# A change to a kernel

A Trainium2 kernel in raw Bass. Each change is traced through the code before it is run; then its result is given, and at the end why.

## The inputs

From the reference program:

~~~python
kernel_name = 'mk_cond_seq_d4_seqx_r4_9f18e1'
~~~

The reference program's inputs, by name, type and shape:

~~~text
x: float32 [4, 512, 512]
itok_B_17_1546: int32 [4]
itok_B_1_2: int32 [4]
_lenS: int32 [4]
L0_cond_Wq: float32 [512, 512]
L0_cond_Wk: float32 [512, 512]
L0_cond_Wv: float32 [512, 512]
L0_cond_Wp: float32 [512, 512]
L0_cond_bp: float32 [512]
L0_cond_cW1: float32 [512, 2048]
L0_cond_cb1: float32 [2048]
L0_cond_cW2: float32 [2048, 512]
L0_cond_cb2: float32 [512]
L0_cond_mW1: float32 [1024, 2048]
L0_cond_mb1: float32 [2048]
L0_cond_mW2: float32 [2048, 512]
L0_cond_mb2: float32 [512]
L1_cond_W_down: float32 [3, 512, 256]
L1_cond_b_down: float32 [3, 256]
L1_cond_W_up: float32 [3, 256, 512]
L1_cond_b_up: float32 [3, 512]
L1_cond_ln_w: float32 [3, 512]
L1_cond_ln_b: float32 [3, 512]
L2_cond_W_down: float32 [3, 512, 256]
L2_cond_b_down: float32 [3, 256]
L2_cond_W_up: float32 [3, 256, 512]
L2_cond_b_up: float32 [3, 512]
L2_cond_gamma: float32 [3, 512]
L2_cond_beta: float32 [3, 512]
L3_cond_W_down: float32 [3, 512, 256]
L3_cond_b_down: float32 [3, 256]
L3_cond_W_up: float32 [3, 256, 512]
L3_cond_b_up: float32 [3, 512]
L3_cond_gamma: float32 [3, 512]
L3_cond_beta: float32 [3, 512]
~~~

## The kernel

This version passes the check below. Parts that the changes do not touch are left out, as marked.

~~~python
from contextlib import ExitStack
import concourse.bass as bass
from concourse import mybir
F32 = mybir.dt.float32
F32R = mybir.dt.float32r
I32 = mybir.dt.int32
ALU = mybir.AluOpType
ACT = mybir.ActivationFunctionType
AX = mybir.AxisListType
P = 128
B = 4
S = 512
V = 512
# ... lines 14 to 17 left out
DT = V // P
MT = KB // P
HT = H // P
SCALE = V ** -0.5
# ... lines 22 to 26 left out
PSLOT = 3
# ... lines 28 to 30 left out
PAIRS = B // 2
QL = HT // 2
QC = 2
NCHUNK = 2 * QL // QC
NCH = PAIRS * NCHUNK
PROD = 7
# ... lines 37 to 43 stand in the diff
AHEAD = 5
RING = 6
NRAW = 3
# ... lines 47 to 54 left out
def aop_at(ci, q):
    p, l, c = chunk_of(ci)
    j = QC * c + q
    return p * AOP + (PROD * QL + 2 * PROD * j if l else PROD * j)
# ... lines 59 to 61 left out
    j, pos = divmod(r - l * PROD * QL, PROD * (l + 1))
    return (p * NCHUNK + l * (NCHUNK // 2) + j // QC, j % QC) + LAYER_STEPS[l][pos]
def used_after(ci, q, prod):
    return aop_at(ci, q) + LAST_OF[chunk_of(ci)[1]][prod] + 1
# ... lines 66 to 71 left out
def build(nc, wts, xin, bias_in, codes_in, experts_in, up_w, dn_w, wdu_all, pp_all, gb_all,
          bup_all, out):
    ctx = ExitStack()
    with ctx:
        base = -(-nc.sbuf_base // 64) * 64
        def at(name, kib, shape, dt=F32):
            return nc.alloc_sbuf_tensor_at(name, shape, dt, offset=base + int(kib * KiB))
        def sem(name):
            return ctx.enter_context(nc.semaphore(name))
# ... lines 81 to 86 left out
        uT = at("uT", 112, [P, 2, DT, S], F32R)
        v_n = at("v_n", 128, [P, 2, DT, V], F32R)
        pT = at("pT", 144, [P, 2, DT, S], F32R)
        wp_s = at("wp_s", 144, [P, 2, DT, V], F32R)
        wq_raw, wk_raw, wv_raw, wp_raw = (at(f"w{n}_raw", 112 + 8 * i, [P, DT, V]) for i, n in enumerate("qkvp"))
        res = at("res", 160, [P, B, DT, S])
# ... lines 93 to 102 stand in the diff
        g_hl = [at(f"g_hl{i}", 144 + 4 * i, [P, 2, S], F32R) for i in range(GHL)]
        u_t, v_t, w_t = (at(n, k, [P, S]) for n, k in (("u_t", 156), ("v_t", 158), ("w_t", 204)))
# ... lines 105 to 111 stand in the diff
        yf = [at(f"yf{i}", 192 + 2 * i, [P, S]) for i in range(DT)]
        wu = [at(f"wu{i}", 88 + 8 * i, [P, 2, MT, V], F32R) for i in range(2)]
        z = [at("z0", 104, [P, DT, V]), at("z1", 136, [P, DT, V])]
        h_hl = [at(f"h_hl{i}", 112 + 8 * i, [P, 2, MT, S], F32R) for i in range(2)]
# ... lines 116 to 141 left out
        feat_i = at("feat_i", 206.5 + 0.875 + 2 / 32, [P, DT], I32)
# ... lines 143 to 148 stand in the diff
        UP = bank[0:DT]
# ... lines 150 to 155 left out
        def f(ap):
            return ap.bitcast(F32)
# ... lines 158 to 174 left out
        dve_done = sem("dve_done")
# ... lines 176 to 185 left out
        t_sum = [sem(f"operand_sums_ready_{i}") for i in range(4)]
        op_hi = [sem(f"operand_hi_done_{i}") for i in range(4)]
        op_lo = [sem(f"operand_lo_done_{i}") for i in range(4)]
        s_astore = sem("second_pair_operands_stored")
        s_aload = [sem(f"second_pair_operand_landed_{i}") for i in range(PROD)]
# ... lines 191 to 193 left out
        aop_lo = sem("weight_operand_lo_done")
        aop_used = sem("weight_operand_used")
# ... lines 196 to 204 left out
        d_evac = sem("down_bank_added")
        s_xs = [sem(f"x_of_pair_landed_{i}") for i in range(PAIRS)]
        y0_sum = sem("y0_summed")
# ... lines 208 to 213 stand in the diff
        t_bc = [sem(f"unit_rows_landed_{i}") for i in range(2)]
# ... lines 215 to 217 left out
        t_y0hi = sem("y0_hi_done")
        t_y0lo = sem("y0_lo_done")
# ... lines 220 to 242 left out
        LOW, HIGH = 0, DT
        J_G, J_U0, J_VP, J_S0 = (DT * i for i in range(4))
        J_LOOP = 4 * DT
        JV, JPV, JU, JS = (J_LOOP + DT * i for i in (0, 2, 3, 4))
        JPT = JV + DT - 1
        PER = 5 * DT
        J_V3 = J_LOOP + (B - 1) * PER
        J_PT3 = J_V3 + DT - 1
        J_PV3 = J_V3 + 2 * DT
        def act_count(n):
            return n - DT * sum(b * PER + JPV + DT <= n for b in range(B))
        def src_pair(pair, y, n):
            return res[:, 2 * pair + n, 2 * y:2 * y + 2, :]
        def aop_src(n):
            ci, q, prod, part = aop_place(n)
            piece = piece_at(ci, q) + part
# ... lines 259 to 263 left out
        def y_ready(u, d):
            if u < 11:
                return t_yf, u * DT + d + 1
            by_act, by_dve = LAST_BY
# ... lines 268 to 277 stand in the diff
            for k in range(DT):
                for i, w in enumerate((wq_raw, wk_raw)):
                    sp.dma_start(w[:, k, :], wts[2 + i, :, k, :]).then_inc(s_wqk[i][k], 16)
            sp.dma_start(res[:, 0, :, :], xin[0]).then_inc(s_x, 16)
            for i, w in enumerate((wv_raw, wp_raw)):
# ... lines 283 to 314 left out
            def raw_piece(n):
                if n >= NRAW:
                    sp.wait_ge(sums_done, 4 * (n - NRAW) + 4)
                    sp.wait_ge(aop_lo, raw_done(n - NRAW)[0] + 1)
                sp.dma_start(rawp[n % NRAW][:, :, :].rearrange("p a n -> p (a n)"), up_w[n % PPIECE]).then_inc(s_raw[n % NRAW], 16)
            def down_weights(t):
# ... lines 321 to 326 stand in the diff
                p, l, c = chunk_of(ci)
# ... lines 328 to 333 left out
                while ci + 1 < NCH and issued < piece_at(ci + 1, 0) + NRAW and issued < PAIRS * PPIECE:
# ... lines 335 to 354 stand in the diff
                if u >= 2:
# ... lines 356 to 358 left out
            def unit_up(u):
                b = u % B
                if u >= 2:
                    sp.wait_ge(t_up, (u - 1) * DT)
                sp.dma_start(f(wu[u % 2][:, :, :, :]),
                             split_sets[bass.ds(u // B * EXPERTS + ex[b], 1), DT * KB // PC:NPC].rearrange("o c p e n -> p e (o c) n")).then_inc(t_wu[u % 2], 16)
# ... lines 365 to 374 left out
                sp.dma_start(bc[b % 2][:, 1, :], beta_bup[bass.ds(row, 1)].to_broadcast([P, V])).then_inc(t_bc[b % 2], 16)
# ... lines 376 to 393 stand in the diff
            unit_rows(1, 0, 1)
# ... lines 395 to 412 left out
        def _(pe):
# ... lines 414 to 482 left out
            def up_rows_ready(ci, q, prod, part):
                p, l, c = chunk_of(ci)
# ... lines 485 to 491 stand in the diff
                    pe.wait_ge(s_aload[prod], 16)
            def up_quad(ci, q):
                l = chunk_of(ci)[1]
                for pos, (prod, part) in enumerate(LAYER_STEPS[l]):
                    n = aop_at(ci, q) + pos
                    up_bank_free(ci, q, prod, part)
                    up_rows_ready(ci, q, prod, part)
                    pe.wait_ge(aop_lo, n + 1)
                    ops = c_ops if part else a_ops
# ... lines 501 to 507 stand in the diff
                Q = QC * ci + q
# ... lines 509 to 523 left out
            for ci in range(NCH):
# ... lines 525 to 527 left out
            def y0_to_rows(b):
# ... lines 529 to 535 stand in the diff
                    if b == 1:
# ... lines 537 to 543 left out
            def t_down_mm(u, b):
                pe.wait_ge(t_wd[u % 2], 16 * (u // 2 + 1))
                for m in range(MT):
                    if u < 2:
                        pe.wait_ge(d_evac, 8 * (NCH - 1) + DT + u * MT + m + 1)
                    elif u == 2:
                        pe.wait_ge(t_hf, (u - 2) * MT + m + 1)
# ... lines 551 to 558 stand in the diff
                                  lambda e: yT[b][:, e, k, :], k == 0, k == DT - 1)
# ... lines 560 to 609 left out
        def _(act):
            def hi_jobs(n, group, dst, scale=None, after=None, tiles=range(DT)):
                for m in tiles:
                    act.wait_ge(bank_full, n + (m + 1))
                    if scale is None:
                        nc.scalar.copy(dst(m), bank[group + m]).then_inc(act_done, 1)
                    else:
                        nc.scalar.activation(dst(m), bank[group + m], ACT.Identity, scale=scale).then_inc(act_done, 1)
                    if after is not None:
                        after(m)
# ... lines 620 to 632 left out
            def n_s(seq, m):
                return seq * DT + (m + 1)
            def attention_hi(s, i, after_sum=0, after_lo=0):
                if after_sum:
                    act.wait_ge(t_sum[s], after_sum)
                if after_lo:
# ... lines 639 to 645 stand in the diff
                    nc.scalar.copy(w[:, 0, k, :], raw_w[:, k, :]).then_inc(qk_hi, 1)
            x_hi_parts(0)
            hi_jobs(J_G, HIGH, lambda m: g_w[:, 0, m, :])
            for i, (w, raw_w) in enumerate(((wvT, wv_raw), (wp_s, wp_raw))):
                act.wait_ge(s_w[i], 16)
                nc.scalar.copy(w[:, 0, :, :], raw_w[:, :, :]).then_inc(s_whi[i], 1)
# ... lines 652 to 655 left out
            exp_jobs(0, LOW)
            for b in range(B - 1):
                n = b * PER
# ... lines 659 to 685 stand in the diff
                ci, q, prod, part = aop_place(n)
                piece = piece_at(ci, q) + part
                if prod in (P1, P2, P4):
                    act.wait_ge(s_raw[piece % NRAW], 16 * (piece // NRAW + 1))
                else:
                    act.wait_ge(sums_done, 4 * piece + {P5: 1, P6: 2, P7: 3, P3: 4}[prod])
# ... lines 692 to 694 left out
            def gelu(ci, q, what):
                p, l, c = chunk_of(ci)
                Q = QC * ci + q
                row, seq = {C11: (0, 0), C12: (0, 1), C21: (1, 0), C22: (1, 1)}[what]
# ... lines 699 to 722 left out
            def g_hi(ci, d):
                t = DSTEP * ci + d
                k, seq = divmod(d, 2)
                q, row = divmod(k, 2)
                act.wait_ge(gelu_done, 4 * (QC * ci + q) + {(0, 0): C11, (0, 1): C12, (1, 0): C21, (1, 1): C22}[row, seq] + 1)
                if t >= GHL:
# ... lines 729 to 747 stand in the diff
                weight_hi(n)
            for ci in range(NCH):
                p, l, c = chunk_of(ci)
                for q in range(QC):
                    for pos in range(len(LAYER_STEPS[l])):
# ... lines 753 to 755 left out
                        if pos == G12_AT[l] and q == 1:
                            gelu(ci, 0, C12)
                        if pos == G22_AT[l]:
                            gelu(ci, q, C22)
                        if pos == G11_AT[l]:
# ... lines 761 to 781 stand in the diff
                            at_ = PRE_AT[l].index(pos)
# ... lines 783 to 786 left out
                for d in range(DSTEP):
# ... lines 788 to 790 left out
                        g_hi(ci, d + 2)
# ... lines 792 to 808 stand in the diff
                    act.wait_ge(t_nmr, nmr_count(u, i))
                    nc.scalar.activation(z[u % 2][:, i, :], z[u % 2][:, i, :], ACT.Identity,
                                         scale=rstd[:, u % 2, i:i + 1], bias=nmr[:, u % 2, i:i + 1]).then_inc(t_zn, 1)
# ... lines 812 to 824 left out
            def y_scale(u, tiles=range(DT)):
                for d in tiles:
# ... lines 827 to 829 left out
                    dst = yf[d][:, :] if u < 8 else res[:, u % B, d, :]
                    nc.scalar.activation(dst, tr_bank(u, d), ACT.Identity,
                                         scale=pp[:, u % B, d:d + 1], bias=pp[:, u % B, 4 + d:5 + d]).then_inc(t_yf, 1)
                if u < 8:
# ... lines 834 to 849 stand in the diff
            y_scale(10)
# ... lines 851 to 853 left out
        def _(dve):
            def lo_jobs(n, group, tile, scale=None, tiles=range(DT), after=None):
                for m in tiles:
                    dve.wait_ge(act_done, act_count(n + (m + 1)))
                    if scale is None:
                        nc.vector.tensor_tensor(tile[:, 1, m, :], bank[group + m], f(tile[:, 0, m, :]), ALU.subtract).then_inc(dve_done, 1)
                    else:
                        nc.vector.scalar_tensor_tensor(out=tile[:, 1, m, :], in0=bank[group + m], scalar=scale, in1=f(tile[:, 0, m, :]),
                                                       op0=ALU.mult, op1=ALU.subtract).then_inc(dve_done, 1)
                    if after is not None:
                        after(m)
# ... lines 865 to 868 left out
            def softmax_jobs(n, seq):
                for m in range(DT):
                    dve.wait_ge(bank_full, n + (m + 1))
                    nc.vector.reduce_max(rowmax[:, m:m + 1], bank[LOW + m], AX.X).then_inc(s_rmax, 1)
                    dve.wait_ge(s_rmax, seq * DT + (m + 1))
                    nc.vector.tensor_scalar(negmax[:, m:m + 1], rowmax[:, m:m + 1], -1.0, None, ALU.mult).then_inc(s_nmax, 1)
                for m in range(DT):
                    dve.wait_ge(act_done, act_count(n + (m + 1)))
# ... lines 877 to 898 stand in the diff
                    dve.wait_ge(t_sum[s], 2)
# ... lines 900 to 906 stand in the diff
                nc.vector.tensor_tensor(w[:, 1, n // 2, :], raw_w[:, n // 2, :], f(w[:, 0, n // 2, :]), ALU.subtract).then_inc(qk_split, 1)
            x_lo_parts(0)
            lo_jobs(J_G, HIGH, g_w)
            for i, (w, raw_w) in enumerate(((wvT, wv_raw), (wp_s, wp_raw))):
                dve.wait_ge(s_whi[i], 1)
                nc.vector.tensor_tensor(w[:, 1, :, :], raw_w[:, :, :], f(w[:, 0, :, :]), ALU.subtract).then_inc(s_wsplit[i], 1)
# ... lines 913 to 921 left out
            for b in range(B):
                nc.vector.scalar_tensor_tensor(out=cbias[:, b, :], in0=feat_f, scalar=codes_f[:, b:b + 1], in1=cb2,
                                               op0=ALU.is_equal, op1=ALU.add).then_inc(s_cbias, 1)
            lo_jobs(J_VP, HIGH, vp_w)
# ... lines 926 to 953 stand in the diff
                dve.wait_ge(aop_hi, n + 1)
                nc.vector.tensor_tensor(ring[n % RING][:, 1, :], aop_src(n), f(ring[n % RING][:, 0, :]), ALU.subtract).then_inc(aop_lo, 1)
# ... lines 956 to 980 left out
            def g_lo(ci, d):
                t = DSTEP * ci + d
                k, seq = divmod(d, 2)
                q, row = divmod(k, 2)
                dve.wait_ge(g_hi_done, t + 1)
                nc.vector.tensor_tensor(g_hl[t % GHL][:, 1, :], g[:, q, 2 * row + seq, :], f(g_hl[t % GHL][:, 0, :]), ALU.subtract).then_inc(g_lo_done, 1)
            def down_add(ci, seq):
                p, l, c = chunk_of(ci)
# ... lines 989 to 997 stand in the diff
                    if l == 1 and c == 0:
                        nc.vector.scalar_tensor_tensor(out=dst, in0=bank[4 * seq + m], scalar=mb2[:, m:m + 1], in1=dst,
                                                       op0=ALU.add, op1=ALU.add).then_inc(d_evac, 1)
                    else:
                        nc.vector.tensor_tensor(dst, bank[4 * seq + m], dst, ALU.add).then_inc(d_evac, 1)
# ... lines 1003 to 1033 stand in the diff
            for ci in range(NCH):
                p, l, c = chunk_of(ci)
                for q in range(QC):
                    for pos in range(len(LAYER_STEPS[l])):
# ... lines 1038 to 1042 left out
                        if pos == W_AT[l]:
                            combine_w(ci, q)
                        if pos == C22_AT[l]:
# ... lines 1046 to 1068 stand in the diff
                            weight_lo(n + AHEAD)
                        if q == 1 and pos in PRE_AT[l]:
                            at_ = PRE_AT[l].index(pos)
# ... lines 1072 to 1075 left out
                for d in range(DSTEP):
                    if d == 0:
                        combine_12(ci, 1)
                    if 1 <= d and d + 2 < DSTEP:
# ... lines 1080 to 1098 stand in the diff
            def factors(u, k, n):
# ... lines 1100 to 1141 left out
            def y_lo(u):
                for d in range(DT):
                    dve.wait_ge(t_yhi, u * DT + d + 1)
                    nc.vector.tensor_tensor(yT[u % B][:, 1, d, :], yf[d][:, :], f(yT[u % B][:, 0, d, :]), ALU.subtract).then_inc(t_ylo, 1)
            def out_scale(u):
                for d in LAST_BY[1]:
# ... lines 1148 to 1163 stand in the diff
                    y0_rows(s + 1)
# ... lines 1165 to 1169 left out
        def _(pool):
# ... lines 1171 to 1185 left out
            def weight_sums(n):
                src, dst = rawp[n % NRAW], asum[n % 2]
                pool.wait_ge(s_raw[n % NRAW], 16 * (n // NRAW + 1))
                if n >= 2:
                    pool.wait_ge(aop_lo, raw_done(n - 2)[1] + 1)
                nc.gpsimd.tensor_tensor(dst[:, 0, :], src[:, 2, :], src[:, 3, :], ALU.add).then_inc(sums_done, 1)
                pool.wait_ge(sums_done, 4 * n + 1)
                nc.gpsimd.tensor_tensor(dst[:, 1, :], dst[:, 0, :], src[:, 0, :], ALU.subtract).then_inc(sums_done, 1)
# ... lines 1194 to 1205 stand in the diff
                i2 = u % 2
# ... lines 1207 to 1260 left out
    args.append(nc.dram_tensor(_OUT, (B, P, DT, S), F32, kind="ExternalOutput").ap())
# ... lines 1262 to 1265 left out
~~~

## The check

Each version is built for the chip and then run in the instruction-level simulator with its race detector on. The run must end, and the outputs must be finite and agree with the reference within bounds. A version can fail by a data race, a semaphore race, a deadlock, NaN or inf, wrong values, a read of memory that it has not written, or a refusal by the build. The simulator fills memory that was never written with NaN and refuses most reads of bytes that still belong to an earlier tile.

## Change 1, to the kernel above

~~~diff
--- before.py
+++ after.py
@@ -37,7 +37,8 @@
 P1, P6, P7, P5, P2, P4, P3 = range(PROD)
 BANK_OF = (0, 1, 2, 3, 0, 2, 3)
 LAYER_STEPS = (tuple((i, 0) for i in range(PROD)),
-               tuple((i, e) for e in range(2) for i in range(4)) + tuple((i, e) for i in range(4, PROD) for e in range(2)))
+               tuple((i, 0) for i in (P1, P6, P7, P5)) + tuple((i, 1) for i in (P1, P7, P5, P6))
+               + tuple((i, e) for i in (P2, P4, P3) for e in range(2)))
 LAST_OF = tuple(tuple(max(n for n, (j, _) in enumerate(steps) if j == i) for i in range(PROD)) for steps in LAYER_STEPS)
 AOP = QL * PROD * 3
 PPIECE = 3 * QL
@@ -93,10 +94,10 @@
         probs = at("probs", 192, [P, DT, S])
         prep = [at(f"prep{i}", k, [P, 2, PC]) for i, k in enumerate((56, 60, 200))]
         bsum = [at(f"bsum{i}", 192 + 2 * i, [P, V]) for i in range(2)]
-        a_ops = at("a_ops", 0, [P, PROD, 2, 2, S], F32R)
+        a_ops = [at(f"a_op{i}", 8 * i, [P, 2, 2, S], F32R) for i in range(PROD)]
         a_t3, a_t4 = (at(f"a_t{3 + i}", 8 * P4 + 4 * i, [P, 2, S]) for i in range(2))
-        c_ops = at("c_ops", 56, [P, PROD, 2, 2, S], F32R)
-        c_t3, c_t4 = (at(f"c_t{3 + i}", 56 + 8 * P4 + 4 * i, [P, 2, S]) for i in range(2))
+        c_ops = [at(f"c_op{i}", 56 + 8 * k, [P, 2, 2, S], F32R) for i, k in enumerate((1, 0, 3, 4, 2, 5, 6))]
+        c_t3, c_t4 = (at(f"c_t{3 + i}", 96 + 4 * i, [P, 2, S]) for i in range(2))
         asum = [at(f"asum{i}", 112 + 4 * i, [P, 4, 2 * P]) for i in range(2)]
         w_hl = [at(f"w_hl{i}", 120 + 4 * i, [P, 2, V], F32R) for i in range(2)]
         g = at("g", 128, [P, QC, 4, S])
@@ -105,7 +106,8 @@
         rawp = [at(f"rawp{i}", 160 + 4 * i, [P, 4, 2 * P]) for i in range(NRAW)]
         wraw = [at(f"wraw{i}", 172 + 2 * i, [P, V]) for i in range(2)]
         ring = [at(f"ring{i}", 192 + 2 * i, [P, 2, 2 * P], F32R) for i in range(RING)]
-        xs = [at(f"xs{i}", k, [P, 2, DT, S]) for i, k in enumerate((56, 48))]
+        xs = [at(f"xs{i}", k, [P, 2, DT, S]) for i, k in enumerate((56, 32))]
+        y0_hl = at("y0_hl", 72, [P, 2, 2, DT, S], F32R)
         yT = [at(f"yT{b}", 16 * b, [P, 2, DT, S], F32R) for b in range(B)]
         wd = [at(f"wd{i}", 64 + 8 * i, [P, 2, DT, KB], F32R) for i in range(2)]
         bup0 = at("bup0", 80, [P, B, V])
@@ -143,6 +145,7 @@
         wdu_split = nc.dram_tensor("wdu_split", (NPIECE, P, 2, PC), F32).ap()
         beta_bup = nc.dram_tensor("beta_bup", ((LAYERS - 1) * EXPERTS, V), F32).ap()
         y0_dram = nc.dram_tensor("y0_spill", (P, 2, DT, S), F32).ap()
+        y0_split = nc.dram_tensor("y0_split", (2, P, 2, DT, S), F32).ap()
         aop_dram = nc.dram_tensor("second_pair_operands", (PROD, P, 2, 2, S), F32).ap()
         psum = ctx.enter_context(nc.psum_tensor("psum", [P, BANKS, 512], F32))
         bank = [psum[:, i, :] for i in range(BANKS)]
@@ -208,6 +211,11 @@
         y0_done = sem("y0_done")
         s_spill = sem("y0_stored")
         s_y0in = [sem(f"y0_landed_{i}") for i in range(2)]
+        y0_hi_done = sem("first_pair_y0_hi_done")
+        y0_lo_done = sem("first_pair_y0_lo_done")
+        s_y0split = sem("first_pair_y0_split_stored")
+        s_yTin = [sem(f"y0_split_landed_{i}") for i in range(2)]
+        x_added = sem("x_of_second_pair_added")
         t_wd = [sem(f"down_weights_landed_{i}") for i in range(2)]
         t_wu = [sem(f"up_weights_landed_{i}") for i in range(2)]
         t_pp = [sem(f"unit_columns_landed_{i}") for i in range(B)]
@@ -268,10 +276,12 @@
             return (t_yf, u * DT + by_act.index(d) + 1) if d in by_act else (t_yv, by_dve.index(d) + 1)
         FINE = 10
         LAST_BY = (0, 2), (1, 3)
-        U_AT, V_AT, W_AT, C22_AT, C21_AT = (1, 5), (2, 6), (3, 7), (4, 8), (6, 12)
-        G12_AT, G22_AT, G11_AT, G21_AT = (1, 1), (5, 9), (5, 10), (6, 13)
+        U_AT, V_AT, W_AT, C22_AT, C21_AT = (1, 5), (2, 8), (3, 8), (4, 9), (6, 12)
+        G12_AT, G22_AT, G11_AT, G21_AT = (1, 1), (5, 10), (5, 11), (6, 13)
         PRE_AT = ((2, 3, 4, 5, 6), (4, 6, 8, 10, 12))
         C22, C11, C21, C12 = range(4)
+        A_ORDER = (P1, P3, P2, P7, P5, P6, P4), (P1, P2, P3, P7, P5, P6, P4)
+        C_ORDER = (P1, P7, P5, P6, P2, P4, P3)
         block = ctx.enter_context(nc.Block())
         @block.sync
         def _(sp):
@@ -321,6 +331,10 @@
                 if t >= 2:
                     sp.wait_ge(w_lo_done, t - 1)
                 sp.dma_start(wraw[t % 2][:, :], dn_w[t % (2 * HT)]).then_inc(s_wraw[t % 2], 16)
+            def next_a_operand(ci, i):
+                sp.wait_ge(s_astore, 16 * PROD)
+                sp.wait_ge(aop_used, aop_at(ci, 1) + LAYER_STEPS[1].index((i, 0)) + 1)
+                sp.dma_start(f(a_ops[i][:, :, :, :]), aop_dram[i]).then_inc(s_aload[i], 16)
             sp.wait_ge(op_lo[0], PROD)
             issued = 0
             for ci in range(NCH):
@@ -335,20 +349,30 @@
                     raw_piece(issued)
                     issued += 1
                 down_weights(4 * ci + 2)
+                if ci == NCHUNK - 1:
+                    for i in (P1, P6, P7, P5):
+                        next_a_operand(ci, i)
+                if ci == NCH - 1:
+                    for b in range(2):
+                        sp.wait_ge(aop_used, aop_at(ci, 1) + 2 + 2 * b)
+                        sp.dma_start(f(yT[b][:, :, :, :]), y0_split[b]).then_inc(s_yTin[b], 16)
                 down_weights(4 * ci + 3)
-                if ci == 0:
+                if 1 <= ci < 4:
                     sp.wait_ge(op_lo[1], PROD)
-                    for i in range(PROD):
-                        sp.dma_start(aop_dram[i], f(c_ops[:, i, :, :, :])).then_inc(s_astore, 16)
+                    for i in ((0, 1, 2), (3, 4), (5, 6))[ci - 1]:
+                        sp.dma_start(aop_dram[i], f(c_ops[i][:, :, :, :])).then_inc(s_astore, 16)
                 if ci == NCHUNK - 1:
-                    sp.wait_ge(s_astore, 16 * PROD)
-                    sp.wait_ge(aop_used, AOP)
-                    for i in range(PROD):
-                        sp.dma_start(f(a_ops[:, i, :, :, :]), aop_dram[i]).then_inc(s_aload[i], 16)
+                    for i in (P2, P4, P3):
+                        next_a_operand(ci, i)
+                    sp.wait_ge(aop_used, used_after(ci, 1, P6))
                     sp.dma_start(xs[0][:, :, :, :], xin[0:2].rearrange("b p k n -> p b k n")).then_inc(s_xs[0], 16)
-                if ci == NCHUNK:
+                if ci == NCHUNK + 1:
                     sp.wait_ge(y0_done, 2)
-                    sp.dma_start(y0_dram, res[:, 2:4, :, :]).then_inc(s_spill, 16)
+                    sp.dma_start(y0_dram, xs[0][:, :, :, :]).then_inc(s_spill, 16)
+                if ci == NCHUNK + 3:
+                    sp.wait_ge(y0_lo_done, DT)
+                    sp.dma_start(y0_split.rearrange("b p e k n -> p b e (k n)"),
+                                 f(y0_hl[:, :, :, :, :].rearrange("p b e k n -> p b e (k n)"))).then_inc(s_y0split, 16)
             split_sets = wdu_split.rearrange("(s c) p e n -> s c p e n", c=NPC)
             def unit_down(u):
                 b = u % B
@@ -376,18 +400,19 @@
             for i in range(PSLOT):
                 sp.wait_ge(p_free[i], 16 * (NPIECE // PSLOT + 1))
             sp.wait_ge(s_bsum_out, 16)
-            sp.wait_ge(s_spill, 16)
-            sp.wait_ge(aop_used, PAIRS * AOP)
+            sp.wait_ge(aop_lo, PAIRS * AOP)
+            sp.wait_ge(aop_used, aop_at(NCH - 1, 1) + LAYER_STEPS[1].index((P4, 0)) + 1)
+            sp.dma_start(xs[1][:, :, :, :], xin[2:4].rearrange("b p k n -> p b k n")).then_inc(s_xs[1], 16)
             sp.dma_start(res[:, 0, :, :], y0_dram[:, 0]).then_inc(s_y0in[0], 16)
             unit_down(0)
             for b in range(B):
                 sp.dma_start(bup0[:, b, :], bup_all[bass.ds(ex[b], 1)].to_broadcast([P, V])).then_inc(t_bup0, 16)
                 unit_columns(b, 0, b)
+            sp.wait_ge(aop_used, PAIRS * AOP)
+            unit_up(0)
             sp.wait_ge(w_lo_done, 4 * NCH)
             sp.dma_start(res[:, 1, :, :], y0_dram[:, 1]).then_inc(s_y0in[1], 16)
             unit_down(1)
-            unit_up(0)
-            sp.dma_start(xs[1][:, :, :, :], xin[2:4].rearrange("b p k n -> p b k n")).then_inc(s_xs[1], 16)
             unit_up(1)
             sp.wait_ge(d_used, 4 * DSTEP * NCH)
             unit_rows(0, 0, 0)
@@ -485,7 +510,7 @@
                 if c or q:
                     return
                 if part:
-                    pe.wait_ge(op_lo[2 + p], prod + 1)
+                    pe.wait_ge(op_lo[2 + p], C_ORDER.index(prod) + 1)
                 elif l == 0 and p == 0:
                     pe.wait_ge(op_lo[0], PROD)
                 elif l == 0:
@@ -501,7 +526,7 @@
                     for kk in range(2):
                         ins = mm3(bank[4 * q + BANK_OF[prod]],
                                   lambda e: ring[n % RING][:, e, kk * P:(kk + 1) * P],
-                                  lambda e: ops[:, prod, e, kk, :],
+                                  lambda e: ops[prod][:, e, kk, :],
                                   prod <= P5 and part == 0 and kk == 0, part == l and kk == 1, skip=prod > P5)
                     ins.then_inc(aop_used, 1)
             def down_bank_free(ci, q, m):
@@ -529,7 +554,7 @@
                 if b < 2:
                     pe.wait_ge(s_y0in[b], 16)
                 else:
-                    pe.wait_ge(y0_done, b + 1)
+                    pe.wait_ge(y0_done, 2 + DT * (b - 1))
                 for i in range(DT):
                     if b == 0:
                         pe.wait_ge(d_evac, 8 * (NCH - 1) + i + 1)
@@ -551,8 +576,10 @@
                     else:
                         pe.wait_ge(t_yf, (u - 3) * DT + m + 1)
                     for k in range(DT):
-                        if m == 0 and u < B:
-                            pe.wait_ge(t_y0lo, u * DT + (k + 1))
+                        if m == 0 and u < 2:
+                            pe.wait_ge(s_yTin[u], 16)
+                        elif m == 0 and u < B:
+                            pe.wait_ge(t_y0lo, (u - 2) * DT + (k + 1))
                         elif m == 0:
                             pe.wait_ge(t_ylo, (u - B) * DT + (k + 1))
                         ins = mm3(down_bank(u, m), lambda e: wd[b % 2][:, e, k, m * P:(m + 1) * P],
@@ -639,7 +666,7 @@
                     act.wait_ge(op_lo[s], after_lo)
                 src = (src_pair(s, 0, 0), src_pair(s, 0, 0), (a_t3, c_t3)[s][:, :, :], src_pair(s, 0, 1),
                        src_pair(s, 1, 0), (a_t4, c_t4)[s][:, :, :], src_pair(s, 1, 1))[i]
-                nc.scalar.copy((a_ops, c_ops)[s][:, i, 0, :, :], src).then_inc(op_hi[s], 1)
+                nc.scalar.copy((a_ops, c_ops)[s][i][:, 0, :, :], src).then_inc(op_hi[s], 1)
             for k in range(DT):
                 for i, (w, raw_w) in enumerate(((wqT, wq_raw), (wkT, wk_raw))):
                     act.wait_ge(s_wqk[i][k], 16)
@@ -659,27 +686,34 @@
                 def piece(c, m):
                     if m < PSLOT:
                         piece_hi(b + 1, c + m)
-                def first_pair_rows(m):
-                    if b == 2 and m < 3:
+                def after_v(m):
+                    piece(0, m)
+                    if b == 2:
                         if m == 0:
                             act.wait_ge(dve_done, PER + JPV + DT)
                         attention_hi(0, (P1, P3, P2)[m])
-                    elif b == 2:
-                        attention_hi(0, P7, after_sum=1)
-                hi_jobs(n + JV, LOW, lambda m: v_n[:, 0, m, :], after=lambda m: piece(0, m), tiles=(0, 1, 2))
-                hi_jobs(n + JPT, HIGH, lambda m: pT[:, 0, m, :], after=first_pair_rows)
+                def after_u(m):
+                    piece(2 * PSLOT, m)
+                    if b == 2 and m == 0:
+                        attention_hi(0, P4, after_sum=4, after_lo=PROD - 1)
+                hi_jobs(n + JV, LOW, lambda m: v_n[:, 0, m, :], after=after_v, tiles=(0, 1, 2))
+                hi_jobs(n + JPT, HIGH, lambda m: pT[:, 0, m, :])
                 hi_jobs(n + JV + DT, LOW, lambda m: v_n[:, 0, m, :], tiles=(3,))
-                if b == 2:
-                    attention_hi(0, P5, after_sum=2)
                 x_hi_parts(b + 1)
                 for m in range(PSLOT):
                     piece(PSLOT, m)
                 if b == 2:
+                    attention_hi(0, P7, after_sum=1)
+                    attention_hi(0, P5, after_sum=2)
                     attention_hi(0, P6, after_sum=3)
-                    attention_hi(0, P4, after_sum=4, after_lo=PROD - 1)
-                hi_jobs(n + JU, HIGH, lambda m: uT[:, 0, m, :], scale=SCALE, after=lambda m: piece(2 * PSLOT, m))
+                hi_jobs(n + JU, HIGH, lambda m: uT[:, 0, m, :], scale=SCALE, after=after_u)
                 exp_jobs(b + 1, LOW)
-            hi_jobs(J_V3, LOW, lambda m: v_n[:, 0, m, :], tiles=(0, 1, 2))
+            def second_pair_direct(m):
+                if m == 0:
+                    act.wait_ge(dve_done, 2 * PER + JPV + DT)
+                if m < 2:
+                    attention_hi(1, (P1, P2)[m])
+            hi_jobs(J_V3, LOW, lambda m: v_n[:, 0, m, :], tiles=(0, 1, 2), after=second_pair_direct)
             hi_jobs(J_PT3, HIGH, lambda m: pT[:, 0, m, :])
             hi_jobs(J_V3 + DT, LOW, lambda m: v_n[:, 0, m, :], tiles=(3,))
             def weight_hi(n):
@@ -729,19 +763,23 @@
                     act.wait_ge(d_used, 4 * (t - GHL + 1))
                 nc.scalar.copy(g_hl[t % GHL][:, 0, :], g[:, q, 2 * row + seq, :]).then_inc(g_hi_done, 1)
             def layer_hi(p, i):
-                if i == 0:
+                if i == P1:
                     act.wait_ge(d_evac, 8 * (p * NCHUNK + 3) + 2)
                     if p == 0:
                         act.wait_ge(s_astore, 16 * PROD)
                     else:
-                        act.wait_ge(y0_done, 2)
+                        act.wait_ge(s_spill, 16)
+                        act.wait_ge(s_y0split, 16)
                 if i in (P6, P7, P5, P4):
-                    act.wait_ge(t_sum[2 + p], {P5: 1, P6: 2, P7: 3, P4: 4}[i])
+                    act.wait_ge(t_sum[2 + p], {P7: 1, P5: 2, P6: 3, P4: 4}[i])
                 if i == P4:
-                    act.wait_ge(op_lo[2 + p], P7 + 1)
+                    act.wait_ge(op_lo[2 + p], C_ORDER.index(P7) + 1)
                 src = (src_pair(1, 0, 0), g[:, 1, 2:4, :], c_t3[:, :, :], g[:, 1, 0:2, :],
                        src_pair(1, 1, 0), c_t4[:, :, :], src_pair(1, 1, 1))[i]
-                nc.scalar.copy(c_ops[:, i, 0, :, :], src).then_inc(op_hi[2 + p], 1)
+                nc.scalar.copy(c_ops[i][:, 0, :, :], src).then_inc(op_hi[2 + p], 1)
+            def first_pair_y0_hi(seq, h):
+                act.wait_ge(y0_done, seq + 1)
+                nc.scalar.copy(y0_hl[:, seq, 0, 2 * h:2 * h + 2, :], xs[0][:, seq, 2 * h:2 * h + 2, :]).then_inc(y0_hi_done, 1)
             act.wait_ge(bank_full, J_PT3 + DT)
             act.wait_ge(p_free[2], 16 * (NPIECE // PSLOT + 1))
             for n in range(AHEAD):
@@ -761,21 +799,21 @@
                             gelu(ci, q, C11)
                         if pos == G21_AT[l]:
                             gelu(ci, q, C21)
-                        if ci == 0 and q == 0 and pos == 1:
+                        if ci == 0 and q == 0 and pos == 3:
                             act.wait_ge(dve_done, J_PV3 + DT)
+                            attention_hi(1, P3)
+                        if ci == 0 and q == 1 and pos == 0:
                             for i in range(2):
                                 act.wait_ge(p_free[i], 16 * (NPIECE // PSLOT + 1))
-                            attention_hi(1, P1)
-                        if ci == 0 and q == 0 and pos == 4:
-                            attention_hi(1, P3)
-                        if ci == 0 and q == 1 and pos == 0:
-                            attention_hi(1, P2)
-                        if ci == 0 and q == 1 and pos == 5:
                             attention_hi(1, P7, after_sum=1)
+                        if ci == 0 and q == 1 and pos == 3:
+                            attention_hi(1, P5, after_sum=2)
+                        if ci == NCHUNK + 1 and pos in (2, 4):
+                            first_pair_y0_hi(q, (2, 4).index(pos))
                         if ci % NCHUNK == 4 and q == 0 and pos == 0:
                             layer_hi(p, P1)
                         if ci % NCHUNK == 4 and q == 0 and pos < PROD - 1:
-                            layer_hi(p, pos + 1)
+                            layer_hi(p, C_ORDER[pos + 1])
                         if n + AHEAD < PAIRS * AOP:
                             weight_hi(n + AHEAD)
                         if q == 1 and pos in PRE_AT[l]:
@@ -792,17 +830,12 @@
                     if d in (2, 4):
                         down_weight_hi(ci, d // 2 + 1)
                     if ci == 0 and d == 1:
-                        attention_hi(1, P5, after_sum=2)
+                        attention_hi(1, P6, after_sum=3)
                     if ci == 0 and d == 4:
-                        attention_hi(1, P6, after_sum=3)
-                    if ci == 0 and d == 6:
                         attention_hi(1, P4, after_sum=4, after_lo=PROD - 1)
             def y0_hi(b):
-                if b < 2:
-                    act.wait_ge(s_y0in[b], 16)
-                else:
-                    act.wait_ge(y0_done, b + 1)
                 for d in range(DT):
+                    act.wait_ge(y0_done, 2 + DT * (b - 2) + d + 1)
                     nc.scalar.copy(yT[b][:, 0, d, :], res[:, b, d, :]).then_inc(t_y0hi, 1)
             def z_norm(u, tiles=range(DT)):
                 for i in tiles:
@@ -834,16 +867,15 @@
                     for d in range(DT):
                         act.wait_ge(t_yf, u * DT + d + 1)
                         nc.scalar.copy(yT[u % B][:, 0, d, :], yf[d][:, :]).then_inc(t_yhi, 1)
-            y0_hi(0)
-            y0_hi(1)
+            y0_hi(2)
             for s in range(12):
                 if 2 <= s < 11:
                     z_norm(s - 2)
                 h_gelu(s)
                 if s == 11:
                     z_norm(9)
-                if s < 2:
-                    y0_hi(2 + s)
+                if s == 0:
+                    y0_hi(3)
                 if 2 <= s:
                     y_scale(s - 2)
             z_norm(10)
@@ -877,22 +909,23 @@
                     nc.vector.reciprocal(rowinv[:, m:m + 1], rowsum[:, m:m + 1]).then_inc(s_rinv, 1)
                     dve.wait_ge(s_rinv, seq * DT + (m + 1))
                     nc.vector.tensor_scalar(probs[:, m, :], probs[:, m, :], rowinv[:, m:m + 1], None, ALU.mult).then_inc(dve_done, 1)
-            def attention_rows(n, group, b):
+            def attention_rows(n, group, b, after=None):
                 for m in range(DT):
                     dve.wait_ge(bank_full, n + (m + 1))
                     nc.vector.tensor_scalar(res[:, b, m, :], bank[group + m], bp[:, m:m + 1], None, ALU.add).then_inc(dve_done, 1)
-            A_ORDER = (P1, P3, P2, P7, P5, P6, P4)
+                    if after is not None:
+                        after(m)
             def attention_lo(s, i):
-                dve.wait_ge(op_hi[s], A_ORDER.index(i) + 1)
+                dve.wait_ge(op_hi[s], A_ORDER[s].index(i) + 1)
                 ops = (a_ops, c_ops)[s]
                 src = (src_pair(s, 0, 0), src_pair(s, 0, 0), (a_t3, c_t3)[s][:, :, :], src_pair(s, 0, 1),
                        src_pair(s, 1, 0), (a_t4, c_t4)[s][:, :, :], src_pair(s, 1, 1))[i]
-                nc.vector.tensor_tensor(ops[:, i, 1, :, :], src, f(ops[:, i, 0, :, :]), ALU.subtract).then_inc(op_lo[s], 1)
+                nc.vector.tensor_tensor(ops[i][:, 1, :, :], src, f(ops[i][:, 0, :, :]), ALU.subtract).then_inc(op_lo[s], 1)
             def attention_sum(s, i):
                 b11, b12, b21, b22 = (src_pair(s, y, n) for y in range(2) for n in range(2))
                 if i == P7:
-                    dve.wait_ge(dve_done, (PER + JPV + DT, J_PV3 + DT)[s])
-                    nc.vector.tensor_tensor((a_t3, c_t3)[s][:, :, :], b22, b12, ALU.subtract).then_inc(t_sum[s], 1)
+                    dve.wait_ge(dve_done, PER + JPV + DT)
+                    nc.vector.tensor_tensor(a_t3[:, :, :], b22, b12, ALU.subtract).then_inc(t_sum[s], 1)
                 if i == P5:
                     nc.vector.tensor_tensor(b12, b12, b11, ALU.subtract).then_inc(t_sum[s], 1)
                 if i == P6:
@@ -900,7 +933,7 @@
                     nc.vector.tensor_tensor(b11, b22, b12, ALU.subtract).then_inc(t_sum[s], 1)
                 if i == P4:
                     dve.wait_ge(t_sum[s], 3)
-                    nc.vector.tensor_tensor((a_t4, c_t4)[s][:, :, :], b21, b11, ALU.subtract).then_inc(t_sum[s], 1)
+                    nc.vector.tensor_tensor(a_t4[:, :, :], b21, b11, ALU.subtract).then_inc(t_sum[s], 1)
             for n in range(2 * DT):
                 w, raw_w = ((wqT, wq_raw), (wkT, wk_raw))[n % 2]
                 dve.wait_ge(qk_hi, n + 1)
@@ -926,28 +959,28 @@
             softmax_jobs(J_S0, 0)
             for b in range(B - 1):
                 n = b * PER
-                def first_pair_rows(m):
-                    if b == 2 and m < 3:
+                def after_v(m):
+                    if b == 2:
                         attention_lo(0, (P1, P3, P2)[m])
-                    elif b == 2:
-                        attention_sum(0, P7)
-                        attention_sum(0, P5)
-                lo_jobs(n + JV, LOW, v_n, tiles=(0, 1, 2))
-                lo_jobs(n + JPT, HIGH, pT, after=first_pair_rows)
+                def after_rows(m):
+                    if b == 2:
+                        attention_sum(0, (P7, P5, P6, P4)[m])
+                        if m > 0:
+                            attention_lo(0, (P7, P5, P6)[m - 1])
+                def after_u(m):
+                    if b == 2 and m == 0:
+                        attention_lo(0, P4)
+                lo_jobs(n + JV, LOW, v_n, tiles=(0, 1, 2), after=after_v)
+                lo_jobs(n + JPT, HIGH, pT)
                 lo_jobs(n + JV + DT, LOW, v_n, tiles=(3,))
-                if b == 2:
-                    attention_lo(0, P7)
-                    attention_lo(0, P5)
                 x_lo_parts(b + 1)
-                if b == 2:
-                    attention_sum(0, P6)
-                    attention_lo(0, P6)
-                    attention_sum(0, P4)
-                    attention_lo(0, P4)
-                attention_rows(n + JPV, LOW, b)
-                lo_jobs(n + JU, HIGH, uT, scale=SCALE)
+                attention_rows(n + JPV, LOW, b, after=after_rows)
+                lo_jobs(n + JU, HIGH, uT, scale=SCALE, after=after_u)
                 softmax_jobs(n + JS, b + 1)
-            lo_jobs(J_V3, LOW, v_n, tiles=(0, 1, 2))
+            def second_pair_direct(m):
+                if m < 2:
+                    attention_lo(1, (P1, P2)[m])
+            lo_jobs(J_V3, LOW, v_n, tiles=(0, 1, 2), after=second_pair_direct)
             lo_jobs(J_PT3, HIGH, pT)
             lo_jobs(J_V3 + DT, LOW, v_n, tiles=(3,))
             def weight_lo(n):
@@ -989,9 +1022,9 @@
                 for m in range(DT):
                     dst = res[:, 2 + seq, m, :]
                     dve.wait_ge(d_used, 4 * DSTEP * ci + 24 + 4 * seq + m + 1)
+                    if ci == NCH - 1:
+                        dve.wait_ge(x_added, seq + 1)
                     if l == 0 and c == 0:
-                        if p == 1:
-                            dve.wait_ge(s_spill, 16)
                         nc.vector.tensor_scalar(dst, bank[4 * seq + m], cbias[:, 2 * p + seq, m:m + 1], None, ALU.add).then_inc(d_evac, 1)
                         continue
                     dve.wait_ge(d_evac, 8 * (ci - 1) + 4 * seq + m + 1)
@@ -1003,31 +1036,41 @@
             def layer_sum(p, i):
                 b11, b12, b21, b22 = (src_pair(1, y, n) for y in range(2) for n in range(2))
                 t1, t2 = g[:, 1, 0:2, :], g[:, 1, 2:4, :]
+                if i == P7:
+                    dve.wait_ge(d_evac, 8 * (p * NCHUNK + 4))
+                    if p == 0:
+                        dve.wait_ge(s_astore, 16 * PROD)
+                    else:
+                        dve.wait_ge(s_y0split, 16)
+                    nc.vector.tensor_tensor(c_t3[:, :, :], b22, b12, ALU.subtract).then_inc(t_sum[2 + p], 1)
                 if i == P5:
-                    dve.wait_ge(d_evac, 8 * (p * NCHUNK + 4))
                     nc.vector.tensor_tensor(t1, b12, b11, ALU.subtract).then_inc(t_sum[2 + p], 1)
                 if i == P6:
-                    dve.wait_ge(t_sum[2 + p], 1)
+                    dve.wait_ge(t_sum[2 + p], 2)
                     nc.vector.tensor_tensor(t2, b22, t1, ALU.subtract).then_inc(t_sum[2 + p], 1)
-                if i == P7:
-                    if p == 0:
-                        dve.wait_ge(s_astore, 16 * PROD)
-                    nc.vector.tensor_tensor(c_t3[:, :, :], b22, b12, ALU.subtract).then_inc(t_sum[2 + p], 1)
                 if i == P4:
-                    dve.wait_ge(t_sum[2 + p], 2)
+                    dve.wait_ge(t_sum[2 + p], 3)
                     nc.vector.tensor_tensor(c_t4[:, :, :], b21, t2, ALU.subtract).then_inc(t_sum[2 + p], 1)
             def layer_lo(p, i):
-                dve.wait_ge(op_hi[2 + p], i + 1)
+                dve.wait_ge(op_hi[2 + p], C_ORDER.index(i) + 1)
                 src = (src_pair(1, 0, 0), g[:, 1, 2:4, :], c_t3[:, :, :], g[:, 1, 0:2, :],
                        src_pair(1, 1, 0), c_t4[:, :, :], src_pair(1, 1, 1))[i]
-                nc.vector.tensor_tensor(c_ops[:, i, 1, :, :], src, f(c_ops[:, i, 0, :, :]), ALU.subtract).then_inc(op_lo[2 + p], 1)
-            def y0_add(p, seq):
-                dve.wait_ge(s_xs[p], 16)
-                dve.wait_ge(d_evac, 8 * NCHUNK * (p + 1))
-                nc.vector.tensor_tensor(res[:, 2 + seq, :, :], res[:, 2 + seq, :, :], xs[p][:, seq, :, :], ALU.add).then_inc(y0_sum, 1)
-            def y0_clip(p, seq):
-                dve.wait_ge(y0_sum, 2 * p + seq + 1)
-                nc.vector.tensor_scalar(res[:, 2 + seq, :, :], res[:, 2 + seq, :, :], 0.0, 1.0, ALU.max, ALU.min).then_inc(y0_done, 1)
+                nc.vector.tensor_tensor(c_ops[i][:, 1, :, :], src, f(c_ops[i][:, 0, :, :]), ALU.subtract).then_inc(op_lo[2 + p], 1)
+            def y0_add(seq):
+                dve.wait_ge(s_xs[0], 16)
+                dve.wait_ge(d_evac, 8 * NCHUNK)
+                nc.vector.tensor_tensor(xs[0][:, seq, :, :], res[:, 2 + seq, :, :], xs[0][:, seq, :, :], ALU.add).then_inc(y0_sum, 1)
+            def y0_clip(seq):
+                dve.wait_ge(y0_sum, seq + 1)
+                nc.vector.tensor_scalar(xs[0][:, seq, :, :], xs[0][:, seq, :, :], 0.0, 1.0, ALU.max, ALU.min).then_inc(y0_done, 1)
+            def x_add(seq):
+                dve.wait_ge(s_xs[1], 16)
+                dve.wait_ge(d_evac, 8 * (NCH - 1))
+                nc.vector.tensor_tensor(res[:, 2 + seq, :, :], res[:, 2 + seq, :, :], xs[1][:, seq, :, :], ALU.add).then_inc(x_added, 1)
+            def second_pair_y0(seq):
+                for m in range(DT):
+                    dve.wait_ge(d_evac, 8 * (NCH - 1) + 4 * seq + m + 1)
+                    nc.vector.tensor_scalar(res[:, 2 + seq, m, :], res[:, 2 + seq, m, :], 0.0, 1.0, ALU.max, ALU.min).then_inc(y0_done, 1)
             for n in range(AHEAD):
                 weight_lo(n)
             attention_rows(J_PV3, HIGH, B - 1)
@@ -1046,23 +1089,24 @@
                             combine_22(ci, q)
                         if pos == C21_AT[l]:
                             combine_21(ci, q)
-                        if ci == 0 and q == 0 and pos == 2:
-                            attention_lo(1, P1)
-                        if ci == 0 and q == 0 and pos == 5:
+                        if ci == 0 and q == 0 and pos == 4:
                             attention_lo(1, P3)
                         if ci == 0 and q == 1 and pos == 1:
-                            attention_lo(1, P2)
-                        if ci == 0 and q == 1 and pos == 4:
-                            attention_sum(1, P7)
+                            attention_lo(1, P7)
+                        if ci == 0 and q == 1 and pos == 5:
+                            attention_lo(1, P5)
                         if ci == NCHUNK and pos == 3:
-                            (y0_add, y0_clip)[q](0, 0)
+                            y0_add(q)
+                        if ci == NCHUNK and pos == 5:
+                            y0_clip(q)
                         if ci % NCHUNK == 4 and q == 0 and pos == 0:
+                            layer_sum(p, P7)
                             layer_sum(p, P5)
+                            layer_lo(p, P1)
+                        if ci % NCHUNK == 4 and q == 0 and 1 <= pos < PROD:
+                            layer_lo(p, C_ORDER[pos])
+                        if ci % NCHUNK == 4 and q == 0 and pos == 1:
                             layer_sum(p, P6)
-                            layer_lo(p, P1)
-                            layer_sum(p, P7)
-                        if ci % NCHUNK == 4 and q == 0 and 1 <= pos < PROD:
-                            layer_lo(p, pos)
                         if ci % NCHUNK == 4 and q == 0 and pos == 3:
                             layer_sum(p, P4)
                         if n + AHEAD < PAIRS * AOP:
@@ -1080,19 +1124,16 @@
                         g_lo(ci, d + 2)
                     if d in (2, 4):
                         down_weight_lo(ci, d // 2 + 1)
-                    if ci == 0 and d in (0, 3, 5):
-                        attention_sum(1, {0: P5, 3: P6, 5: P4}[d])
-                    if ci == 0 and d in (1, 2, 4, 6):
-                        attention_lo(1, {1: P7, 2: P5, 4: P6, 6: P4}[d])
-                    if ci == NCHUNK and d == 0:
-                        y0_add(0, 1)
-                    if ci == NCHUNK and d == 1:
-                        y0_clip(0, 1)
+                    if ci == 0 and d in (2, 5):
+                        attention_lo(1, {2: P6, 5: P4}[d])
+                    if ci == NCH - 1 and d in (2, 3):
+                        x_add(d - 2)
                 down_add(ci, 0)
                 down_add(ci, 1)
             def y0_rows(b):
                 dve.wait_ge(t_bup0, 16 * B)
-                dve.wait_ge(t_y0lo, (b + 1) * DT)
+                if b >= 2:
+                    dve.wait_ge(t_y0lo, (b - 1) * DT)
                 dve.wait_ge(t_rows_full, (b + 1) * DT)
                 for i in range(DT):
                     nc.vector.tensor_tensor(res[:, b, i, :], UP[i], bup0[:, b, :], ALU.add).then_inc(t_res_done, 1)
@@ -1148,16 +1189,14 @@
                     dve.wait_ge(t_tr, u * DT + d + 1)
                     nc.vector.tensor_scalar(res[:, u % B, d, :], tr_bank(u, d), pp[:, u % B, d:d + 1], pp[:, u % B, 4 + d:5 + d],
                                             ALU.mult, ALU.add).then_inc(t_yv, 1)
+            second_pair_y0(0)
+            second_pair_y0(1)
             y0_rows(0)
             for s in range(13):
                 if s < 12:
                     h_lo(s)
                 if s == 0:
                     y0_rows(1)
-                    y0_add(1, 0)
-                    y0_clip(1, 0)
-                    y0_add(1, 1)
-                    y0_clip(1, 1)
                 if 1 <= s < 13:
                     z_stats(s - 1)
                 if 1 <= s < 3:
@@ -1194,12 +1233,32 @@
                 nc.gpsimd.tensor_tensor(dst[:, 2, :], src[:, 0, :], src[:, 2, :], ALU.subtract).then_inc(sums_done, 1)
                 pool.wait_ge(sums_done, 4 * n + 3)
                 nc.gpsimd.tensor_tensor(dst[:, 3, :], src[:, 1, :], dst[:, 1, :], ALU.subtract).then_inc(sums_done, 1)
+            def second_pair_sums(h):
+                b11, b12, b21, b22 = (src_pair(1, y, n) for y in range(2) for n in range(2))
+                if h == 0:
+                    pool.wait_ge(dve_done, J_PV3 + DT)
+                    nc.gpsimd.tensor_tensor(c_t3[:, :, :], b22, b12, ALU.subtract).then_inc(t_sum[1], 1)
+                    nc.gpsimd.tensor_tensor(b12, b12, b11, ALU.subtract).then_inc(t_sum[1], 1)
+                else:
+                    pool.wait_ge(t_sum[1], 2)
+                    nc.gpsimd.tensor_tensor(b11, b22, b12, ALU.subtract).then_inc(t_sum[1], 1)
+                    pool.wait_ge(t_sum[1], 3)
+                    nc.gpsimd.tensor_tensor(c_t4[:, :, :], b21, b11, ALU.subtract).then_inc(t_sum[1], 1)
+            def first_pair_y0_lo(seq):
+                for h in range(2):
+                    pool.wait_ge(y0_hi_done, 2 * seq + h + 1)
+                    hl = y0_hl[:, seq, :, 2 * h:2 * h + 2, :]
+                    nc.gpsimd.tensor_tensor(hl[:, 1, :, :], xs[0][:, seq, 2 * h:2 * h + 2, :], f(hl[:, 0, :, :]), ALU.subtract).then_inc(y0_lo_done, 1)
             pool.wait_ge(bank_full, J_V3)
             for n in range(PAIRS * PPIECE):
                 weight_sums(n)
-            for b in range(B):
+                if n in (1, 2):
+                    second_pair_sums(n - 1)
+                if n in (PPIECE + 4, PPIECE + 5):
+                    first_pair_y0_lo(n - PPIECE - 4)
+            for b in range(2, B):
                 for d in range(DT):
-                    pool.wait_ge(t_y0hi, b * DT + d + 1)
+                    pool.wait_ge(t_y0hi, (b - 2) * DT + d + 1)
                     nc.gpsimd.tensor_tensor(yT[b][:, 1, d, :], res[:, b, d, :], f(yT[b][:, 0, d, :]), ALU.subtract).then_inc(t_y0lo, 1)
             pool.wait_ge(s_half, 1)
             for u in range(12):
~~~

### Trace

1. Hunks in order.
- `LAYER_STEPS[1]`: part 1 order becomes P1, P7, P5, P6.
- `a_ops`, `c_ops` become lists of 8 KiB tensors; `c_ops` slots are permuted; `c_t3`, `c_t4` at 96 and 100.
- `xs[1]` moves to 32; new `y0_hl` at 72; DRAM `y0_split`; five new semaphores.
- `*_AT` positions, `A_ORDER` per pair, `C_ORDER`.
- SP: `next_a_operand`, `yT[0:2]` loads, `aop_dram` stores over ci 1 to 3, spill from `xs[0]`, `y0_split` store, reordered tail.
- PE: waits on `op_lo`, `y0_done`, `s_yTin`, `t_y0lo`.
- ACT: moved `attention_hi`, `layer_hi`, `first_pair_y0_hi`, `y0_hi`.
- DVE: moved `attention_sum`/`attention_lo`, `layer_sum`, `y0_add`, `y0_clip`, `x_add`, `second_pair_y0`.
- Pool: `second_pair_sums`, `first_pair_y0_lo`.

2. Constants. `8 * (p * NCHUNK + 4)` and `ci % NCHUNK == 4` give NCHUNK = 8, QL = 8, NCH = 16, AOP = 168, PPIECE = 24; DT = 4; DSTEP = 8 from `24 + 4 * seq`. P1..P3 are 0..6 in the order P1, P6, P7, P5, P2, P4, P3.

3. Layout in KiB. `a_ops`: P1 0, P6 8, P7 16, P5 24, P2 32, P4 40, P3 48. `c_ops` with (1,0,3,4,2,5,6): P1 64, P6 56, P7 80, P5 88, P2 72, P4 96, P3 104. `c_t3` and `c_t4` lie in the P4 slot. `xs[0]` spans 56–72 (P6, P1); `y0_hl` is 2·2·4·512·4 = 32768 bytes, 72–104 (P2, P7, P5, P4); `xs[1]` spans 32–48. All of it lies inside ranges already allocated.

4. Layer 1 positions: 0–3 part 0, then (P1,1) 4, (P7,1) 5, (P5,1) 6, (P6,1) 7, P2 8–9, P4 10–11, P3 12–13. LAST_OF: P1 4, P7 5, P5 6, P6 7, P2 9. Old U 5, V 6, W 7, C22 8 stood one past P1, P6, P7, P5 ends (4, 5, 6, 7). New U 5 follows P1; V 8 follows P6; W 8 follows P7; C22 9 comes after both on DVE. G22 10 and G11 11 follow. The combine bodies are left out; `used_after` takes `LAST_OF`, so it tracks the new order.

5. `next_a_operand` at ci = 7: `aop_at(7,1)` = 56 + 14·7 = 154; waits are 155..158 for P1, P6, P7, P5, then 163, 165, 167. Each is the last part 0 read of that slot. PE reaches 167 within `up_quad(7,1)` without `down_weights(30)` or `(31)`, provided its raw pieces are issued before, as in the passing order. `xs[0]` waits for 154 + 7 + 1 = 162, covering (P1,1) and (P6,1), the last readers of 56–72.

6. `yT[b]` loads at ci = 15: `aop_at(15,1)` = 322; waits 324 (P1, P6, bytes 0–16) and 326 (P7, P5, 16–32). The source `y0_split` was stored under `s_y0split`; SP does not wait on it, but ACT did in `layer_hi(1, P1)` at ci = 12, and later `weight_hi` → `aop_lo` → `aop_used` carries that order to SP.

7. `y0_add` reads `res[:, 2+seq]` at ci = 8 after `d_evac` 64. `down_add(8)` overwrites it on DVE without `s_spill`; between them `y0_clip` waits `y0_sum` 1 and 2, which orders both reads first. `y0_done`: 2 from `y0_clip`, then 8 from `second_pair_y0`, all on DVE. PE waits 6 for b = 2 and 10 for b = 3; ACT waits 3..6 and 7..10. The counts agree.

8. `y0_hl` writes at ci = 9 follow `y0_done`, hence `s_xs[0]` and DVE's progress into ci = 8. Do they follow PE's last reads of P2 and P4 part 1 (n = 163, 165)? ACT's `weight_hi(n + AHEAD)` reuses ring slots of pair 1 and its `gelu` calls in ci = 8 depend on later matmuls; matmuls complete in program order, per the Trainium skill, "TensorE: Matmul & The Clock Gate". Pool's `first_pair_y0_lo` at n = 28, 29 needs ACT at ci = 9; layer 0 chunks use pieces 24,25 (ci 8), 26,27 (ci 9), 28,29 (ci 10); `weight_sums(28)` precedes the wait, and piece 29 is needed only after ACT has made y0 hi 1 and 2 at q = 0. Piece 30 follows hi 3, 4 at ci = 9, q = 1. No cycle forms. Four `y0_lo_done` meet SP's wait of DT.

9. `second_pair_sums(0)`: Pool waits only `dve_done` J_PV3 + DT, writes `c_t3` (96–100), then overwrites b12 = `res[:, 3, 0:2]`. Who reads b12 before? `attention_hi(1, P5)` reads it after, under `after_sum=2`. The first Pool instruction reads b12 and the second writes it with no wait between; each core works the same partitions in order, the same form as the old DVE pair (P7, then P5 without a wait), and a write after read on one queue. What else held 96–100? The old code waited `p_free[0..1]` before writing 56–64 only; `prep` is at 56, 60, 200. Tensors of lines 81–86 may lie below 112 and are left out; J_PV3 + DT is the last attention job, so PE has finished with them.

10. `second_pair_sums(1)` overwrites b11 = `res[:, 2, 0:2]`, read by `attention_hi(1, P1)` and `attention_lo(1, P1)`. Those precede `lo_jobs(J_PT3)` and `attention_rows(J_PV3)` on DVE; `attention_lo` waits `op_hi[1]` 1, and Pool waits the later `dve_done`. The ACT read is ordered; the DVE read is earlier on the in-order queue than the increment waited for.

11. `second_pair_direct` writes `c_ops[P1]` (64–72) and `c_ops[P2]` (72–80) during sequence 3, after `bank_full` J_V3 + 1 and + 2. Are those bytes still live for PE? The attention tensors (x parts, `wvT`, `g_w`, `vp_w`) are declared in the lines left out. The permutation picks exactly these two slots, avoiding 56–64; tiles `(3,)` at J_V3 + DT still need the V operands, whose offsets are not printed. The P1 source is ready by `dve_done` 2·PER + JPV + DT; the P2 source `res[:, 2, 2:4]` likewise.

12. First pair. ACT order of `op_hi[0]`: P1, P3, P2, P7, P5, P6, P4, matching `A_ORDER[0]`. ACT waits `t_sum[0]` 1..3 before `hi_jobs(JU)`; DVE raises them inside `attention_rows(JPV)`, needing `bank_full` of the JPV jobs, which come before JU on PE. `attention_sum(0, P6)` overwrites b11 after its readers; `attention_lo(0, P7)` runs before ACT's P4 overwrite, guarded by `after_lo=6`. The writes of P1, P3, P2 (0–8, 48–56, 32–40) move earlier, after `bank_full` JV + m; their earlier owners are unprinted.

13. Second pair order on ACT: P1, P2, P3, P7, P5, P6, P4, matching `A_ORDER[1]`. P6 (56–64) comes after the `p_free` waits. `down_add(0)` overwrites `res[:, 2:4]` after `attention_lo(1, P4)`, which follows `t_sum[1]` 4.

14. Layer operands. `t_sum` order P7, P5, P6, P4 matches {1,2,3,4}. ACT pos 0 waits for sums 1; pos 1 for 2; pos 2 for 3 (DVE pos 1); pos 4 for 4. `op_lo` 2 guards `c_t3`. For p = 1, `s_spill` and `s_y0split` free 56–104.

15. Tail. `xs[1]` waits 322 + 10 + 1 = 333, past P2 and P4 part 0. `x_add` at d = 2, 3 needs only up-phase progress; `aop_lo` 336 frees `rawp` under `res[:, 0]`. `unit_down(0)` writes `wd[0]` (64–72, P1 last read n = 326), and the loop after it writes `bup0` at 80–88 (P7, 327). `unit_up(0)` waits 336. `s_spill` is ordered through ACT. `yT[2]` hi at 32–48 follows `y0_done` 3, after both `x_add`. `y0_rows(2)` waits `t_y0lo` 4.

16. Weighing. No printed line shows a fault; counts, orders and aliases close. The riskiest printed access is the `xs[1]` load over `a_ops` P2 and P4, closed by the wait on `aop_used` 333. Remaining risk lies in the earlier operand writes over unprinted attention tensors and the Pool write after read. A pass is expected.

Verdict before the run: it passes the check (chance of passing: 66 in 100).

### Result

The version passed the check. It also gave the right result on a Trainium2 chip.

## Why change 1 passed

A near version failed with a data race:

~~~text
RaceCondition: Single-core race (core 0)
WRITE(c_t3_86) without proper synchronization with prior op READ(y0_hl_112) that updates first_pair_y0_split_stored to 16, but this WRITE only waited on first_pair_y0_split_stored >= 0. The prior op is SDMA packets on HWDGE queue of SP (qSPDynamicHW) engines 0,1,2,3,4,5,6,7,8,9,10,11,12,13,14,15 (#191 on engine 0).
[cut]
~~~

From that version to this one:

~~~diff
--- before.py
+++ after.py
@@ -1041,4 +1041,6 @@
                     if p == 0:
                         dve.wait_ge(s_astore, 16 * PROD)
+                    else:
+                        dve.wait_ge(s_y0split, 16)
                     nc.vector.tensor_tensor(c_t3[:, :, :], b22, b12, ALU.subtract).then_inc(t_sum[2 + p], 1)
                 if i == P5:
~~~

The tightest spot is a new alias. `y0_hl` starts at 72 KiB and holds 2·2·4·512·4 = 32768 bytes, so it covers 72 to 104; `c_t3` lies at 96 to 100 inside it. SP stores `y0_hl` to `y0_split` at `ci == NCHUNK + 3`, raising `s_y0split`. One chunk later DVE writes `c_t3` in `layer_sum(1, P7)`.

ACT's `act.wait_ge(s_y0split, 16)` in `layer_hi` does not cover that write. The change makes `layer_sum(p, P7)` the first of these DVE calls, ahead of `layer_lo(p, P1)`, whose `op_hi` wait would carry ACT's order over. Its other wait, on `d_evac`, says nothing about the DMA. The kernel before the change had no `y0_hl`.

The closing line is `dve.wait_ge(s_y0split, 16)` in the `else` branch. The near version lacks it, and its message names this pair: WRITE(c_t3_86) against READ(y0_hl_112), with first_pair_y0_split_stored waited only to >= 0 where 16 is needed.

The rule comes from the message: a compute write over a DMA's source must be ordered after that DMA's completion, here shown by its full count. The Trainium skill, "DMA: Bandwidth & Descriptors", agrees that only the full 16 marks a finished transfer. This version also gave the right result on a chip; the near version there: not run.

The trace in hindsight. One count is false: step 1 says five new semaphores, but `s_yTin` is a list of two, so the five new names make six. Step 14 held the deciding place, in one line: "`s_spill` and `s_y0split` free 56–104". It is true, but it did not separate ACT's wait from DVE's, and the DVE wait is the one that guards `c_t3`. Step 16 ranked the `xs[1]` load as riskiest and left this alias out.

Steps 2, 4, 9, 11 and 12 rested on left-out lines: the constants, the combine bodies and the offsets of the attention tensors. Step 9 closed the Pool write after read on b12 partly by likeness to the old DVE pair. The pass settles both doubts of step 16 for the check: neither the earlier operand writes nor that Pool pair was reported.

To carry over. When a change places a new SBUF tensor over existing ones and stores it by DMA, list every engine that next writes those bytes and check that each waits for the store's full count, itself or through a wait that comes before the write. Recheck this where calls were reordered, since another engine's wait carries over only after the semaphore that links the two.
